# A change to a kernel

A Trainium2 kernel in raw Bass for eight cores. Each change is traced through the code before it is run; then its result is given, and at the end why.

## The inputs

From the reference program:

~~~python
kernel_name = 'mk_seq_preln_d1_jaxref_1024_004a15'
def setup_inputs(seed: int = 0):
    np.random.seed(seed)
    _w = jnp.asarray
    def _L0_attn_setup():
        import jax, jax.numpy as jnp
        import numpy as np
        key = jax.random.key(seed)
        ks = jax.random.split(key, 6)
        B, S, E, N, D = (2, 2048, 1024, 16, 64)
        x = jax.random.normal(ks[0], (B, S, E), dtype=jnp.float32)
        proj_weight = jax.random.normal(ks[1], (E, N, D), dtype=jnp.float32) / jnp.sqrt(float(E))
        attn_weight = jax.random.normal(ks[2], (N, D, D), dtype=jnp.float32) * 0.02
        value_weight = jax.random.normal(ks[3], (N, D, D), dtype=jnp.float32) * 0.02
        lim = 1.0 / np.sqrt(E)
        out_w = jax.random.uniform(ks[4], (E, E), dtype=jnp.float32, minval=-lim, maxval=lim)
        out_b = jax.random.uniform(ks[5], (E,), dtype=jnp.float32, minval=-lim, maxval=lim)
        return {'x': x, 'proj_weight': proj_weight, 'attn_weight': attn_weight, 'value_weight': value_weight, 'out_w': out_w, 'out_b': out_b}
    _L0_attn_in = _L0_attn_setup()
    def _L0_ffn_setup():
        import jax, jax.numpy as jnp
        import numpy as np
        HIDDEN = 1024
        INNER = 4096
        def _weight_quant(w):
            scale = 1.0 / jnp.clip(jnp.mean(jnp.abs(w)), 1e-05)
            wq = jnp.clip(jnp.round(w * scale), -1.0, 1.0) / scale
            return w + jax.lax.stop_gradient(wq - w)
        def _act_quant(x):
            scale = 127.0 / jnp.clip(jnp.max(jnp.abs(x), axis=-1, keepdims=True), 1e-05)
            xq = jnp.clip(jnp.round(x * scale), -128.0, 127.0) / scale
            return x + jax.lax.stop_gradient(xq - x)
        def _bitlinear(x, w):
            return jnp.einsum('bsi,oi->bso', _act_quant(x), _weight_quant(w))
        key = jax.random.key(seed)
        k0, k1, k2, k3 = jax.random.split(key, 4)
        x = jax.random.normal(k0, (4, 2048, HIDDEN), dtype=jnp.float32)
        w_gate = jax.random.normal(k1, (INNER, HIDDEN), dtype=jnp.float32) / np.sqrt(HIDDEN)
        w_up = jax.random.normal(k2, (INNER, HIDDEN), dtype=jnp.float32) / np.sqrt(HIDDEN)
        w_down = jax.random.normal(k3, (HIDDEN, INNER), dtype=jnp.float32) / np.sqrt(INNER)
        return {'x': x, 'w_gate': w_gate, 'w_up': w_up, 'w_down': w_down}
    _L0_ffn_in = _L0_ffn_setup()
    _d = {
        "L0_attn_x": _L0_attn_in["x"],
        "L0_attn_proj_weight": _L0_attn_in["proj_weight"],
        "L0_attn_attn_weight": _L0_attn_in["attn_weight"],
        "L0_attn_value_weight": _L0_attn_in["value_weight"],
        "L0_attn_out_w": _L0_attn_in["out_w"],
        "L0_attn_out_b": _L0_attn_in["out_b"],
        "L0_ffn_w_gate": _L0_ffn_in["w_gate"],
        "L0_ffn_w_up": _L0_ffn_in["w_up"],
        "L0_ffn_w_down": _L0_ffn_in["w_down"],
    }
    _x0 = _d["L0_attn_x"]
    _d["L0_attn_x"] = jax.random.normal(jax.random.fold_in(jax.random.key(seed), 1), (4, 4096, 1024), dtype=_x0.dtype)
    del _x0
    return _d
~~~

## The kernel

This version passes the check below. Parts that the changes do not touch are left out, as marked.

~~~python
import numpy as np
import concourse.bass as bass
import concourse.mybir as mybir
from concourse.bass_utils import run_bass_kernel_spmd
from contextlib import ExitStack
F32 = mybir.dt.float32
BF16 = mybir.dt.bfloat16
F8 = mybir.dt.float8e4
ALU = mybir.AluOpType
AFT = mybir.ActivationFunctionType
AX = mybir.AxisListType
M23 = 1.5 * 2.0**23
S, E = 4096, 1024
SEQ = 2048
INNER = 4096
NP = 8
NB = 8
NT = 32
NRC = 32
NBK = 32
NIT = NBK * NRC
NBT = NIT // 2
NTT = SEQ // 128
NIB = INNER // 512
NCH = 24
FIRST = ([("q", 0, k) for k in range(4)] +
         [("ws",), ("mht",), ("mhb",), ("mt", 0), ("mb", 0)])
JOB_AFTER = {}
for _p in range(1, NP):
    _jobs = [("q", _p, k) for k in range(4)] + [("mt", _p), ("mb", _p)]
    for _k, _j in enumerate(_jobs):
        JOB_AFTER[64 * (_p - 1) + 20 + 4 * _k] = _j
for _k in range(16):
    JOB_AFTER[64 * 7 + 6 + 3 * _k] = ("w", _k // 2, _k % 2)
JOB_NO = {j: i for i, j in enumerate(FIRST + [JOB_AFTER[t] for t in sorted(JOB_AFTER)])}
def stored_before(s):
    return sum(1 for u in range(s) if u % 8 >= 2 and u % 4 == s % 4)
def tile_after(s):
    if s < 0 or s % 2:
        return None
    r = 4 * (s // 8 + 1) + (s % 8) // 2
    return r if r < NT else None
TR_NO = {("x", 0): 0}
# ... lines 44 to 49 left out
def build_program():
    nc = bass.Bass("TRN2", target_bir_lowering=False)
    x_full = nc.dram_tensor("x_full", [S, E], F32, kind="ExternalInput").ap()
    pw_h = nc.dram_tensor("pw", [E, E], F32, kind="ExternalInput").ap()
    awp_h = nc.dram_tensor("awp", [8 * 128, 64], F32, kind="ExternalInput").ap()
    vwt_h = nc.dram_tensor("vwt", [8 * 128, 64], F32, kind="ExternalInput").ap()
    owT_h = nc.dram_tensor("owT", [E, E], F32, kind="ExternalInput").ap()
    ob_h = nc.dram_tensor("ob", [1, E], F32, kind="ExternalInput").ap()
    wgT_h = nc.dram_tensor("wgT", [E, INNER], F32, kind="ExternalInput").ap()
    wuT_h = nc.dram_tensor("wuT", [E, INNER], F32, kind="ExternalInput").ap()
    wdT_h = nc.dram_tensor("wdT", [INNER, E], F32, kind="ExternalInput").ap()
    id32_h = nc.dram_tensor("id32", [128, 128], F32, kind="ExternalInput").ap()
    idbf_h = nc.dram_tensor("idbf", [128, 128], BF16, kind="ExternalInput").ap()
    msk_h = nc.dram_tensor("msk", [8, 16], F32, kind="ExternalInput").ap()
    y_h = nc.dram_tensor("y", [SEQ, E], F32, kind="ExternalOutput").ap()
    h_d = nc.dram_tensor("h_d", [NP, 128, 2, S], BF16, kind="Internal").ap()
    at_d = nc.dram_tensor("at_d", [NTT, 128, NP, 2, 128], BF16, kind="Internal").ap()
    rc_d = nc.dram_tensor("rc_d", [NBK, 2, 512], F32, kind="Internal").ap()
    wgq_h = nc.dram_tensor("wgq", [128, NIB, 8, 512], F8, kind="Internal").ap()
    wuq_h = nc.dram_tensor("wuq", [128, NIB, 8, 512], F8, kind="Internal").ap()
    wdq_h = nc.dram_tensor("wdq", [128, 32, E], F8, kind="Internal").ap()
    def w_chunk(c):
        if c < 8:
            return wgT_h[c * 128:(c + 1) * 128, :]
        if c < 16:
            return wuT_h[(c - 8) * 128:(c - 7) * 128, :]
        if c < 24:
            return wdT_h[(c - 16) * 512:(c - 15) * 512, :].rearrange("(t q) n -> q t n", q=128)
        return owT_h[(c - 24) * 512:(c - 23) * 512, :].rearrange("(t q) n -> q t n", q=128)
    es = ExitStack()
    sem = lambda n: es.enter_context(nc.semaphore(n))
    def alloc(st, n, s, d):
        return st.enter_context(nc.sbuf_tensor(n, s, d))
    def psum(st, n, d=F32, w=512):
        return st.enter_context(nc.psum_tensor(n, [128, w], d))
    id32 = alloc(es, "id32s", [128, 128], F32)
    idb = alloc(es, "idb", [128, 128], BF16)
    ones32 = alloc(es, "ones32", [128, 128], F32)
# ... lines 88 to 90 left out
    asum = alloc(es, "asum", [128, 48], F32)
    asum3 = alloc(es, "asum3", [128, 3], F32)
    wbar = alloc(es, "wbar", [128, 3], F32)
    sw = alloc(es, "sw", [128, 3], F32)
    m23 = alloc(es, "m23", [128, 2], F32)
    mhp = alloc(es, "mhp", [128, NP, NB], F32)
    mh = alloc(es, "mh", [128, NP], F32)
    mhB = alloc(es, "mhB", [128, 16], F32)
    mx = alloc(es, "mx", [8, 2], F32)
    mrhs = alloc(es, "mrhs", [8, 16], F32)
    mq = alloc(es, "mq", [128, 4], F32)
# ... lines 102 to 109 left out
    raw = alloc(at, "raw", [128, 2, 4096], F32)
# ... lines 111 to 120 left out
        pw_hi = alloc(p1, "pw_hi", [128, 8, E], BF16)
        pw_lo = alloc(p1, "pw_lo", [128, 8, E], BF16)
# ... lines 123 to 140 left out
        ps = [psum(p2, f"ps{i}") for i in range(4)]
# ... lines 142 to 144 left out
        pm = psum(p2, "pm")
# ... lines 146 to 166 left out
    f_fo = alloc(ff, "f_fo", [128, 2], F32)
    f_gu = alloc(ff, "f_gu", [128, INNER], F32)
    f_wd = alloc(ff, "f_wd", [128, 32, E], F8)
    pf_g = [psum(ff, f"pf_g{i}") for i in range(2)]
    pf_u = [psum(ff, f"pf_u{i}") for i in range(2)]
    pf_t = [psum(ff, f"pf_t{i}", BF16, 1024) for i in range(2)]
    pf_d = [psum(ff, f"pf_d{i}") for i in range(2)]
    ff.close()
    def x_row(i):
        return (xr if i % 4 < 2 else xr2)[:, i % 2, :]
    d_c = sem("d_c"); v_c = sem("v_c"); d_bd = sem("d_bd"); g_bd0 = sem("g_bd0")
    g_bd = sem("g_bd")
    d_xa = [sem(f"d_xa{i}") for i in range(4)]
    d_pw = [sem(f"d_pw{i}") for i in range(8)]
    a_pw = sem("a_pw"); g_pw = sem("g_pw")
    v_var = sem("v_var"); a_std = sem("a_std"); v_ln = sem("v_ln"); a_hi = sem("a_hi")
    v_lo = sem("v_lo"); t_tr = sem("t_tr"); a_ht = sem("a_ht"); v_lt = sem("v_lt")
    t_h = sem("t_h"); a_hh = sem("a_hh"); v_hl = sem("v_hl")
    d_hs = [sem(f"d_hs{i}") for i in range(4)]
    d_raw = [sem("d_raw0"), sem("d_raw1")]; a_wa = sem("a_wa")
    v_as = sem("v_as"); v_mh = sem("v_mh"); t_ms = sem("t_ms"); v_ms = sem("v_ms")
    d_hb = [sem("d_hb0"), sem("d_hb1")]
    d_vt = [sem("d_vt0"), sem("d_vt1")]
    t_s = sem("t_s"); a_e = sem("a_e"); v_wl = sem("v_wl"); t_av = sem("t_av")
# ... lines 191 to 197 left out
    d_wg = [sem(f"d_wg{i}") for i in range(NIB)]
    d_wu = [sem(f"d_wu{i}") for i in range(NIB)]
    d_wd = [sem(f"d_wd{i}") for i in range(4)]
    f_var = sem("f_var"); f_std = sem("f_std"); f_xqd = sem("f_xqd")
    f_tr = sem("f_tr"); f_te = sem("f_te")
    f_g = sem("f_g"); f_si = sem("f_si"); f_u = sem("f_u"); f_gud = sem("f_gud")
    f_gqd = sem("f_gqd"); f_dn = sem("f_dn"); f_y = sem("f_y")
    d_y = [sem(f"d_y{i}") for i in range(4)]
    job_bank = {("q", 0, k): ps[k] for k in range(4)}
    pm_before, last = {}, None
    for j in JOB_NO:
        if j not in job_bank:
            pm_before[j] = last
            last = j
    def h_part(s, l):
        if s % 8 < 2:
            return hb[:, s % 8, l, (s // 8) * 512:(s // 8 + 1) * 512]
        return hst[:, s % 4, l, :]
    blk = es.enter_context(nc.Block())
    @blk.sync
    def _(sy):
        def load_x(r):
            if r >= 4:
                sy.wait_ge(v_ln, r - 3)
            sy.dma_start(out=xa[:, r % 4, :],
                         in_=x_full[r * 128:(r + 1) * 128, :]).then_inc(d_xa[r % 4], 16)
        sy.dma_start(out=idb[:], in_=idbf_h).then_inc(d_c, 16)
        for k in range(8):
            if k % 2 == 0:
                load_x(k // 2)
            sy.dma_start(out=raw[:, k // 4, (k % 4) * E:(k % 4 + 1) * E],
                         in_=pw_h[k * 128:(k + 1) * 128, :]).then_inc(d_pw[k], 16)
        sy.dma_start(out=id32[:], in_=id32_h).then_inc(d_c, 16)
        sy.dma_start(out=msk[:], in_=msk_h).then_inc(d_c, 16)
        sy.wait_ge(g_bd0, 1)
        for k, src in ((0, awp_h), (1, vwt_h)):
            sv = src.rearrange("(p t d) e -> t d p e", p=NP, t=2)
            for t in range(2):
                sy.dma_start(out=bdf[64 * t:64 * t + 64, k, :, 64 * t:64 * t + 64],
                             in_=sv[t]).then_inc(d_bd, 16)
        for s in range(-1, 64):
            if tile_after(s + 1) is not None:
                r = tile_after(s + 1)
                if r == 4:
                    load_x(4)
                    load_x(5)
                if r + 2 < NT:
                    load_x(r + 2)
            if s >= 8 and s % 2 == 0 and (s - 8) // 2 < NCH:
                c = (s - 8) // 2
                if c < 2:
                    sy.wait_ge(a_pw, 8)
                    sy.wait_ge(g_pw, 8)
                else:
                    sy.wait_ge(a_wa, 2 * c - 2)
                sy.dma_start(out=raw[:, c % 2, :], in_=w_chunk(c)).then_inc(d_raw[c % 2], 16)
        def load_hb(p):
            sy.dma_start(out=hb[:, p % 2], in_=h_d[p]).then_inc(d_hb[p % 2], 16)
        def turn_h(p):
            for l in range(2):
                src = hb[:, p, l, :] if p < 2 else h_d[p, :, l, :]
                sy.dma_start_transpose(out=vv[p % 2][:, l], in_=src).then_inc(d_vt[p % 2], 16)
        def load_raw(c):
            if c < 2:
                sy.wait_ge(a_wa, 48)
            elif c < NCH + 2:
                sy.wait_ge(a_tq, c - 1)
            sy.dma_start(out=raw[:, c % 2, :], in_=w_chunk(c)).then_inc(d_raw[c % 2], 16)
        sy.wait_ge(v_hl, 58)
        sy.wait_ge(v_ln, NT)
        turn_h(0)
# ... lines 269 to 334 left out
            sy.wait_ge(f_op, 2 * (i - 1))
            sy.dma_start(out=atl[:, i % 2], in_=at_d[i]).then_inc(d_atl[i % 2], 16)
    @blk.gpsimd
    def _(gp):
        gp.memset(bdf[:], 0.0)
        gp.drain().then_inc(g_bd0, 1)
        for k in range(8):
            src = raw[:, k // 4, (k % 4) * E:(k % 4 + 1) * E]
            gp.wait_ge(a_pw, k + 1)
            gp.tensor_tensor(pw_lo[:, k, :], src, pw_hi[:, k, :],
                             ALU.subtract).then_inc(g_pw, 1)
        gp.wait_ge(d_bd, 64)
        for k in range(2):
            gp.tensor_copy(bd[:, 2 * k], bdf[:, k])
        gp.drain()
        for k in range(2):
            gp.tensor_tensor(bd[:, 2 * k + 1], bdf[:, k], bd[:, 2 * k], ALU.subtract)
        gp.drain().then_inc(g_bd, 1)
        for s in range(64):
            b, p = s // 8, s % 8
            if p < 2:
                continue
            gp.wait_ge(v_hl, s + 1)
            gp.dma_start(out=h_d[p, :, :, b * 512:(b + 1) * 512],
                         in_=hst[:, s % 4]).then_inc(d_hs[s % 4], 16)
        def store_ternary(c):
            m, k = c // 8, c % 2
            gp.wait_ge(a_tq, c + 1)
            if c < 16:
                dst = (wgq_h, wuq_h)[m][:, :, c % 8, :]
                gp.dma_start(out=dst, in_=qb[:, k, :].rearrange("q (b n) -> q b n", n=512)
                             ).then_inc(o_wq[k], 16)
            else:
                t0 = 4 * (c - 16)
                gp.dma_start(out=wdq_h[:, t0:t0 + 4, :],
                             in_=qb[:, k, :].rearrange("q (b n) -> q b n", n=E)
                             ).then_inc(o_wq[k], 16)
        def split_ow(c):
            k, t0 = c % 2, 4 * (c - NCH)
            gp.wait_ge(d_raw[k], 16 * (NCH // 2 + c // 2 + 1))
            buf = raw[:, k, :].rearrange("q (t n) -> q t n", n=E)
            for t in range(4):
                for e in (0, 512):
                    gp.tensor_copy(ow_hi[:, t0 + t, e:e + 512], buf[:, t, e:e + 512])
                    gp.drain()
                    gp.tensor_tensor(ow_lo[:, t0 + t, e:e + 512], buf[:, t, e:e + 512],
                                     ow_hi[:, t0 + t, e:e + 512], ALU.subtract)
            gp.drain().then_inc(g_ow, 1)
        def x_bias(i):
            gp.wait_ge(d_x[i % 4], 16 * (i // 4 + 1))
            gp.tensor_tensor(x_row(i), x_row(i), obb[:], ALU.add).then_inc(g_xb, 1)
# ... lines 386 to 417 left out
    def _(te):
        def transpose_tile(r):
            k = r % 2
            te.wait_ge(v_lo, r + 1)
            if r >= 2:
                te.wait_ge(a_ht, r - 1)
                te.wait_ge(v_lt, r - 1)
            for c in range(8):
                te.transpose(pth[k][:, c * 128:(c + 1) * 128],
                             lhi[:, k, c * 128:(c + 1) * 128], idb[:])
            for c in range(8):
                mm = te.transpose(ptl[k][:, c * 128:(c + 1) * 128],
                                  llo[:, k, c * 128:(c + 1) * 128], idb[:])
            mm.then_inc(t_tr, 1)
        def job(kind, p=0, k=0):
            j = (kind, p, k)[:{"q": 3, "w": 3, "mt": 2, "mb": 2}.get(kind, 1)]
            if j not in job_bank:
                if pm_before[j] is not None:
                    te.wait_ge(v_ms, JOB_NO[pm_before[j]] + 1)
            elif kind == "q":
                te.wait_ge(a_ht, NT)
                te.wait_ge(v_lt, NT)
            out = job_bank.get(j, pm)
            h = hb[:, p % 2]
            if kind == "q":
                if p == 0:
                    te.wait_ge(g_bd, 1)
                    te.wait_ge(v_hl, 57)
                elif k == 0 and p >= 2:
                    te.wait_ge(d_hb[p % 2], 16 * (p // 2))
                for i, (al, hl) in enumerate(((0, 0), (0, 1), (1, 0))):
                    mm = te.matmul(out[:], bd[:, al, p, :], h[:, hl, k * 512:(k + 1) * 512],
                                   start=(i == 0), stop=(i == 2))
            elif kind == "w":
                te.wait_ge(g_ow, 2)
                for i, (vl, o) in enumerate(((2, ow_hi), (2, ow_lo), (3, ow_hi))):
                    mm = te.matmul(out[:], bd[:, vl, p, :], o[:, p, k * 512:(k + 1) * 512],
                                   start=(i == 0), stop=(i == 2))
            elif kind == "mt":
                te.wait_ge(v_ms, JOB_NO["q", p, 3] + 1)
                mm = te.transpose(pm[0:4, 0:128], mq[:], id32[:])
            elif kind == "mb":
                mm = te.matmul(pm[:, 0:8], ones32[0:4, :], mrhs[0:4, 0:8],
                               start=True, stop=True)
            elif kind == "ws":
                te.wait_ge(v_as, 1)
                mm = te.matmul(pm[:, 0:3], ones32[:], asum3[:], start=True, stop=True)
            elif kind == "mht":
                te.wait_ge(v_mh, 1)
                mm = te.transpose(pm[0:8, 0:128], mh[:], id32[:])
            else:
                mm = te.matmul(pm[:, 0:16], ones32[0:8, :], mrhs[:], start=True, stop=True)
            mm.then_inc(t_ms, 1)
        te.wait_ge(d_c, 48)
        for r in range(4):
            transpose_tile(r)
        for s in range(64):
            b, p = s // 8, s % 8
            if p == 0:
                te.wait_ge(a_ht, 4 * b + 4)
                te.wait_ge(v_lt, 4 * b + 4)
            if s >= 4:
                te.wait_ge(v_hl, s - 3)
            for j, (w, l) in enumerate(((pw_hi, lnT_hi), (pw_hi, lnT_lo), (pw_lo, lnT_hi))):
                for c in range(8):
                    if s == 0 and j == 0:
                        te.wait_ge(g_pw, c + 1)
                    mm = te.matmul(ph[s % 4][:], w[:, c, p * 128:(p + 1) * 128],
                                   l[:, b % 2, c, :], start=(j == 0 and c == 0),
                                   stop=(j == 2 and c == 7))
            mm.then_inc(t_h, 1)
            if tile_after(s) is not None:
                transpose_tile(tile_after(s))
            if 57 <= s < 61:
                job("q", 0, s - 57)
        te.wait_ge(v_hl, 64)
        for j in FIRST[4:]:
            job(*j)
        def scores(it):
            p, sc, rc = it // 128, (it // 32) % 4, it % 32
            if it % 128 == 0:
                te.wait_ge(v_ms, JOB_NO["q", p, 3] + 1)
            if it >= 2:
                te.wait_ge(a_e, 2 * (it - 1))
            h, q = hb[:, p % 2], qq[p % 2]
            for j, (hl, ql) in enumerate(((0, 0), (0, 1), (1, 0))):
                for hx in range(2):
                    mm = te.matmul(ps[2 * (it % 2) + hx][:],
                                   h[64 * hx:64 * hx + 64, hl, rc * 128:(rc + 1) * 128],
                                   q[64 * hx:64 * hx + 64, ql, sc * 512:(sc + 1) * 512],
                                   start=(j == 0), stop=(j == 2), tile_position=(64 * hx, 0))
                    if j == 2:
                        mm.then_inc(t_s, 1)
        w16 = w32.bitcast(BF16)
        def value(it, w, vl, first=False, last=False):
            n, rc, v = it // 32, it % 32, vv[(it // 128) % 2]
            for g in range(4):
                te.matmul(av[n % 2][32 * g:32 * g + 32, :], v[:, vl, rc, 32 * g:32 * g + 32],
                          w[g // 2], start=(first and rc == 0), stop=(last and rc == 31),
                          tile_position=(0, 32 * g))
        def batch(t):
# ... lines 519 to 535 left out
            for i, it in enumerate(its):
                for g, w in enumerate((whi[i][0], wl[i][0], whi[i][1], wl[i][1])):
                    mm = te.matmul(psm[32 * g:32 * g + 32, :], onesb[:], w,
                                   start=(it % 32 == 0), stop=(it % 32 == 31),
                                   tile_position=(0, 32 * g))
            mm.then_inc(t_av, 1)
        scores(0)
        scores(1)
        for t in range(NBT):
            if t + 1 < NBT:
                scores(2 * t + 2)
                scores(2 * t + 3)
            batch(t)
            if t in JOB_AFTER:
                job(*JOB_AFTER[t])
        def out_proj(i):
            te.wait_ge(d_atl[i % 2], 16 * (i // 2 + 1))
            for eh in range(2):
                if i == 0:
                    te.wait_ge(v_at, NBK - 1)
                    te.wait_ge(v_ms, len(JOB_NO))
                    te.wait_ge(g_ow, 2)
                else:
# ... lines 559 to 561 left out
                for j, (al, o) in enumerate(((0, ow_hi), (0, ow_lo), (1, ow_hi))):
                    for p in range(NP):
                        mm = te.matmul(pf_d[eh][:], atl[:, i % 2, p, al, :],
                                       o[:, p, eh * 512:(eh + 1) * 512],
                                       start=(j == 0 and p == 0), stop=(j == 2 and p == 7))
                mm.then_inc(f_op, 1)
        def x_transpose(i):
            k = TR_NO["x", i]
            te.wait_ge(f_xqd, i + 1)
            if k >= 2:
                te.wait_ge(f_te, k - 1)
            else:
                te.wait_ge(v_sm, NBK)
                te.wait_ge(v_at, NBK)
            for c in range(8):
                mm = te.transpose(pf_t[k % 2][:, c * 128:(c + 1) * 128],
                                  f_xq[:, c * 128:(c + 1) * 128], idb[:])
            mm.then_inc(f_tr, 1)
        out_proj(0)
        for i in range(NTT + 1):
# ... lines 582 to 585 left out
            if i < NTT:
                te.wait_ge(f_te, TR_NO["x", i] + 1)
                for ib in range(NIB):
# ... lines 589 to 593 left out
                    for c in range(8):
                        mm = te.matmul(pf_g[n % 2][:], f_xT[:, i % 2, c * 128:(c + 1) * 128],
                                       f_wg[:, ib, c], start=(c == 0), stop=(c == 7))
                    mm.then_inc(f_g, 1)
                    if i == 0:
                        te.wait_ge(d_wu[ib], 16)
                    if n >= 2:
                        te.wait_ge(f_gud, n - 1)
                    for c in range(8):
                        mm = te.matmul(pf_u[n % 2][:], f_xT[:, i % 2, c * 128:(c + 1) * 128],
                                       f_wu[:, ib, c], start=(c == 0), stop=(c == 7))
                    mm.then_inc(f_u, 1)
            if i + 1 < NTT:
                x_transpose(i + 1)
            if i >= 1:
                j = i - 1
                for c in range(4):
# ... lines 611 to 613 left out
                    for ic in range(8):
                        o = c * 1024 + ic * 128
                        mm = te.transpose(pf_t[k % 2][:, ic * 128:(ic + 1) * 128],
                                          f_gq[:, o:o + 128], idb[:])
                    mm.then_inc(f_tr, 1)
                for eh in range(2):
                    te.wait_ge(f_x1, 2 * min(j + 2, NTT - 1) + eh + 1)
                    if j:
                        te.wait_ge(f_y, 2 * (j - 1) + eh + 1)
                    for ic in range(32):
                        if eh == 0 and ic % 8 == 0:
                            te.wait_ge(f_te, TR_NO["g", j, ic // 8] + 1)
                            if j == 0:
                                te.wait_ge(d_wd[ic // 8], 16)
                        mm = te.matmul(pf_d[eh][:], f_gT[:, ic * 128:(ic + 1) * 128],
                                       f_wd[:, ic, eh * 512:(eh + 1) * 512],
                                       start=(ic == 0), stop=(ic == 31))
                    mm.then_inc(f_dn, 1)
    @blk.scalar
    def _(ac):
        def split_pw(k):
            ac.wait_ge(d_pw[k], 16)
            ac.copy(pw_hi[:, k, :], raw[:, k // 4, (k % 4) * E:(k % 4 + 1) * E]
                    ).then_inc(a_pw, 1)
        def std_hi(r):
            k = r % 2
            ac.wait_ge(v_var, r + 1)
            ac.activation(sd[:, k:k + 1], mv[:, k, 1:2], AFT.Sqrt, bias=eps_t[:, 0:1],
                          scale=1.0).then_inc(a_std, 1)
            ac.wait_ge(v_ln, r + 1)
            if r >= 2:
                ac.wait_ge(t_tr, r - 1)
            ac.copy(lhi[:, k, :], lnt[:, k, :]).then_inc(a_hi, 1)
        def tile_hi(r):
            b, t = r // 4, r % 4
            ac.wait_ge(t_tr, r + 1)
            ac.copy(lnT_hi[:, b % 2, :, t * 128:(t + 1) * 128],
                    pth[r % 2][:].rearrange("q (c n) -> q c n", n=128)).then_inc(a_ht, 1)
        ac.wait_ge(v_c, 1)
        for r in range(4):
            split_pw(2 * r)
            split_pw(2 * r + 1)
            std_hi(r)
            if r:
                tile_hi(r - 1)
        tile_hi(3)
        for s in range(-1, 64):
            if tile_after(s + 1) is not None:
                std_hi(tile_after(s + 1))
            if s < 0:
                continue
            ac.wait_ge(t_h, s + 1)
            if s % 8 >= 2 and stored_before(s):
                ac.wait_ge(d_hs[s % 4], 16 * stored_before(s))
            ac.copy(h_part(s, 0), ph[s % 4][:]).then_inc(a_hh, 1)
            if tile_after(s) is not None:
                tile_hi(tile_after(s))
            if 12 <= s < 60:
                u = s - 12
                c, o = u // 2, (u % 2) * 2048
                ac.wait_ge(d_raw[c % 2], 16 * (c // 2 + 1))
                buf = raw[:, c % 2, o:o + 2048]
                ac.activation(buf, buf, AFT.Abs, accum_out=asum[:, u:u + 1]).then_inc(a_wa, 1)
        for it in range(NIT):
            p, sc = it // 128, (it // 32) % 4
            for hx in range(2):
                if it % 128 == 0 and hx == 0:
                    ac.wait_ge(v_ms, JOB_NO["mb", p] + 1)
                ac.wait_ge(t_s, 2 * it + hx + 1)
                if it >= 4:
# ... lines 684 to 705 left out
        def std(i):
            ac.wait_ge(f_var, i + 1)
            ac.activation(f_c[:, 0:1], f_mv[:, 1:2], AFT.Sqrt, bias=eps_t[:, 0:1],
                          scale=1.0).then_inc(f_std, 1)
        def x_evac(i):
            k = TR_NO["x", i]
            ac.wait_ge(f_tr, k + 1)
            if i >= 2:
                ac.wait_ge(f_u, (i - 1) * NIB)
            ac.copy(f_xT[:, i % 2, :], pf_t[k % 2][:]).then_inc(f_te, 1)
        std(0)
        x_evac(0)
        for i in range(NTT + 1):
# ... lines 719 to 730 left out
            if i >= 1:
                j = i - 1
                for c in range(4):
                    k = TR_NO["g", j, c]
                    ac.wait_ge(f_tr, k + 1)
                    if j:
                        ac.wait_ge(f_dn, 2 * j)
                    ac.copy(f_gT[:, c * 1024:(c + 1) * 1024], pf_t[k % 2][:]).then_inc(f_te, 1)
    @blk.vector
    def _(v):
        v.memset(eps_t[:], 1e-5)
        v.memset(m23[:, 0:1], M23)
        v.memset(m23[:, 1:2], -M23)
        v.memset(onesb[:], 1.0)
        v.memset(ones32[:], 1.0)
        v.drain().then_inc(v_c, 1)
        def norm(r):
            k = r % 2
            v.wait_ge(d_xa[r % 4], 16 * (r // 4 + 1))
            v.bn_stats(bn[:, k, 0:6], xa[:, r % 4, 0:512])
            v.bn_stats(bn[:, k, 6:12], xa[:, r % 4, 512:1024])
            v.drain()
            v.bn_aggr(mv[:, k, :], bn[:, k, :])
            v.drain().then_inc(v_var, 1)
            v.wait_ge(a_std, r + 1)
            v.reciprocal(rs[:, k:k + 1], sd[:, k:k + 1])
            v.drain()
            if r >= 2:
                v.wait_ge(a_hi, r - 1)
            v.tensor_scalar(lnt[:, k, :], xa[:, r % 4, :], mv[:, k, 0:1], rs[:, k:k + 1],
                            ALU.subtract, ALU.mult)
            v.drain().then_inc(v_ln, 1)
        def norm_lo(r):
            k = r % 2
            v.wait_ge(a_hi, r + 1)
            if r >= 2:
                v.wait_ge(t_tr, r - 1)
            v.tensor_tensor(llo[:, k, :], lnt[:, k, :], lhi[:, k, :],
                            ALU.subtract).then_inc(v_lo, 1)
        def tile_lo(r):
            b, t = r // 4, r % 4
            v.wait_ge(t_tr, r + 1)
            v.tensor_copy(lnT_lo[:, b % 2, :, t * 128:(t + 1) * 128],
                          ptl[r % 2][:].rearrange("q (c n) -> q c n", n=128)).then_inc(v_lt, 1)
        def maxima(np_):
            v.reduce_max(mx[0:np_, :], pm[0:np_, 0:128].rearrange("q (t d) -> q t d", t=2),
                         axis=AX.X)
            v.drain()
            mr = mrhs[0:np_, 0:2 * np_].rearrange("q (j t) -> q t j", t=2)
            mk = msk[0:np_, 0:2 * np_].rearrange("q (j t) -> q t j", t=2)
            for t in range(2):
                v.tensor_scalar(mr[:, t, :], mk[:, t, :], mx[0:np_, t:t + 1], None, ALU.mult)
        def job(kind, p=0, k=0):
            j = (kind, p, k)[:{"q": 3, "w": 3, "mt": 2, "mb": 2}.get(kind, 1)]
            v.wait_ge(t_ms, JOB_NO[j] + 1)
            bank = job_bank.get(j, pm)
            if kind == "w":
                hi = ow_hi[:, p, k * 512:(k + 1) * 512]
                v.tensor_copy(hi, bank[:])
                v.drain()
                v.tensor_tensor(ow_lo[:, p, k * 512:(k + 1) * 512], bank[:], hi, ALU.subtract)
            elif kind == "q":
                hi = qq[p % 2][:, 0, k * 512:(k + 1) * 512]
                v.tensor_copy(hi, bank[:])
                v.reduce_max(mq[:, k:k + 1], bank[:], axis=AX.X, apply_absolute_value=True)
                v.drain()
                v.tensor_tensor(qq[p % 2][:, 1, k * 512:(k + 1) * 512], bank[:], hi,
                                ALU.subtract)
            elif kind == "mt":
                maxima(4)
            elif kind == "mb":
                src = pm[:, 0:8].rearrange("q (j t) -> q t j", t=2)
                to = cb[:, p % 2, :].rearrange("q (j t) -> q t j", t=2)
                for t in range(2):
                    v.tensor_scalar(to[:, t, :], src[:, t, :],
                                    mhB[:, 2 * p + t:2 * p + t + 1], None, ALU.mult)
            elif kind == "ws":
                v.tensor_scalar(wbar[:], pm[:, 0:3], 1.0 / (E * INNER), 1e-5,
                                ALU.mult, ALU.max)
                v.drain()
                v.reciprocal(sw[:], wbar[:])
            elif kind == "mht":
                maxima(8)
            else:
                v.tensor_scalar(mhB[:], pm[:, 0:16], -1.01, None, ALU.mult)
            v.drain().then_inc(v_ms, 1)
        for r in range(4):
            norm(r)
            norm_lo(r)
            if r:
                tile_lo(r - 1)
        tile_lo(3)
        for s in range(-1, 64):
            r = tile_after(s + 1)
            if r is not None:
                norm(r)
            if s >= 0:
                b, p = s // 8, s % 8
                v.wait_ge(a_hh, s + 1)
                v.reduce_max(mhp[:, p, b:b + 1], h_part(s, 0), axis=AX.X,
                             apply_absolute_value=True)
                v.tensor_tensor(h_part(s, 1), ph[s % 4][:], h_part(s, 0),
                                ALU.subtract).then_inc(v_hl, 1)
            if r is not None:
                norm_lo(r)
            if tile_after(s) is not None:
                tile_lo(tile_after(s))
            if 58 <= s < 62:
                job("q", 0, s - 58)
        v.wait_ge(a_wa, 48)
        v.reduce_sum(asum3[:], asum[:].rearrange("q (m c) -> q m c", m=3), axis=AX.X)
        v.drain().then_inc(v_as, 1)
        v.reduce_max(mh[:], mhp[:], axis=AX.X)
        v.drain().then_inc(v_mh, 1)
        for j in FIRST[4:]:
            job(*j)
        w16 = w32.bitcast(BF16)
        def low(it):
            k = it % 4
            v.wait_ge(a_e, 2 * it + 2)
            if it >= 4:
                v.wait_ge(t_av, it // 2 - 1)
            v.tensor_tensor(wlo[:, k, :], w32[:, k, :], w16[:, k, 1::2],
                            ALU.subtract).then_inc(v_wl, 1)
        def sums_out(n):
            v.wait_ge(t_av, 16 * n + 16)
            v.tensor_copy(sums[:], psm[:]).then_inc(v_sm, 1)
        def recips(n):
            v.wait_ge(d_t, 64 * (n + 1))
            tv = t16[:].rearrange("q (h l c) -> q h l c", h=2, l=2)
            rv = rcp[:].rearrange("q (h c) -> q h c", h=2)
            v.tensor_tensor(rv, tv[:, :, 0, :], tv[:, :, 1, :], ALU.add)
            v.drain()
            v.reciprocal(rcp[:], rcp[:])
            v.drain().then_inc(v_rc, 1)
        def normed(n):
            v.wait_ge(d_rb, 32 * (n + 1))
            if n:
                v.wait_ge(g_ah, n)
            v.tensor_tensor(at32[:], av[n % 2][:], rbc[:],
                            ALU.mult).then_inc(v_at, 1)
        for t in range(NBT):
            n, bt = t // 16, t % 16
            low(2 * t)
            low(2 * t + 1)
            if n and bt == 0:
                sums_out(n - 1)
            if n and bt == 3:
                recips(n - 1)
            if n and bt == 7:
                normed(n - 1)
            if t - 1 in JOB_AFTER:
                job(*JOB_AFTER[t - 1])
        def x_one(i):
            v.wait_ge(g_xb, i + 1)
            for eh in range(2):
                v.wait_ge(f_op, 2 * i + eh + 1)
                xd = x_row(i)[:, eh * 512:(eh + 1) * 512]
                v.tensor_tensor(xd, xd, pf_d[eh][:], ALU.add).then_inc(f_x1, 1)
            v.drain()
        def stats(i):
            if i:
                v.wait_ge(f_std, i)
            xt = x_row(i)
            v.bn_stats(f_bn[:, 0:6], xt[:, 0:512])
            v.bn_stats(f_bn[:, 6:12], xt[:, 512:1024])
            v.drain()
            v.bn_aggr(f_mv[:], f_bn[:])
            v.drain().then_inc(f_var, 1)
            v.tensor_scalar(f_d[:], xt, f_mv[:, 0:1], None, ALU.subtract)
            v.drain()
            v.reduce_max(f_c[:, 1:2], f_d[:], axis=AX.X, apply_absolute_value=True)
        def quant_rows(i):
# ... lines 904 to 919 left out
            if i:
                v.wait_ge(f_tr, TR_NO["x", i - 1] + 1)
            v.tensor_scalar(f_xq[:], f_d[:], -M23, None, ALU.add).then_inc(f_xqd, 1)
        def result(j):
            for eh in range(2):
                v.wait_ge(f_dn, 2 * j + eh + 1)
                xd = x_row(j)[:, eh * 512:(eh + 1) * 512]
                v.scalar_tensor_tensor(xd, pf_d[eh][:], f_fo[:, j % 2:j % 2 + 1], xd,
                                       ALU.mult, ALU.add).then_inc(f_y, 1)
        sums_out(NBK - 1)
        recips(NBK - 1)
# ... lines 931 to 934 left out
        for i in range(NTT):
# ... lines 936 to 939 left out
            for ib in range(NIB):
# ... lines 941 to 944 left out
                v.tensor_tensor(gu, f_sg[:, n % 2, :], pf_u[n % 2][:],
                                ALU.mult).then_inc(f_gud, 1)
                v.drain()
                v.reduce_max(f_mx[:, ib:ib + 1], gu, axis=AX.X, apply_absolute_value=True)
# ... lines 949 to 995 left out
    id32 = np.eye(128, dtype=np.float32)
# ... lines 997 to 1012 left out
~~~

## The check

Each version is built for the chip and then run in the instruction-level simulator with its race detector on. The run must end, and the outputs must be finite and agree with the reference within bounds. A version can fail by a data race, a semaphore race, a deadlock, NaN or inf, wrong values, a read of memory that it has not written, or a refusal by the build. The simulator fills memory that was never written with NaN and refuses most reads of bytes that still belong to an earlier tile.

## Change 1, to the kernel above

~~~diff
--- before.py
+++ after.py
@@ -24,8 +24,8 @@
 NIB = INNER // 512
 NCH = 24
 FIRST = ([("q", 0, k) for k in range(4)] +
-         [("ws",), ("mht",), ("mhb",), ("mt", 0), ("mb", 0)])
-JOB_AFTER = {}
+         [("mht", 0), ("mhb", 0), ("mt", 0), ("ws",), ("mb", 0)])
+JOB_AFTER = {1: ("mht", 1), 3: ("mhb", 1)}
 for _p in range(1, NP):
     _jobs = [("q", _p, k) for k in range(4)] + [("mt", _p), ("mb", _p)]
     for _k, _j in enumerate(_jobs):
@@ -174,10 +174,10 @@
     ff.close()
     def x_row(i):
         return (xr if i % 4 < 2 else xr2)[:, i % 2, :]
-    d_c = sem("d_c"); v_c = sem("v_c"); d_bd = sem("d_bd"); g_bd0 = sem("g_bd0")
+    d_id = sem("d_id"); d_c = sem("d_c"); v_c = sem("v_c"); d_bd = sem("d_bd"); g_bd0 = sem("g_bd0")
     g_bd = sem("g_bd")
     d_xa = [sem(f"d_xa{i}") for i in range(4)]
-    d_pw = [sem(f"d_pw{i}") for i in range(8)]
+    d_pw = [sem(f"d_pw{i}") for i in range(16)]
     a_pw = sem("a_pw"); g_pw = sem("g_pw")
     v_var = sem("v_var"); a_std = sem("a_std"); v_ln = sem("v_ln"); a_hi = sem("a_hi")
     v_lo = sem("v_lo"); t_tr = sem("t_tr"); a_ht = sem("a_ht"); v_lt = sem("v_lt")
@@ -204,6 +204,8 @@
     f_gqd = sem("f_gqd"); f_dn = sem("f_dn"); f_y = sem("f_y")
     d_y = [sem(f"d_y{i}") for i in range(4)]
     job_bank = {("q", 0, k): ps[k] for k in range(4)}
+    job_bank.update({("mht", 0): ps[0], ("mhb", 0): ps[1], ("mt", 0): ps[2], ("ws",): ps[0],
+                     ("mb", 0): ps[3]})
     pm_before, last = {}, None
     for j in JOB_NO:
         if j not in job_bank:
@@ -221,12 +223,13 @@
                 sy.wait_ge(v_ln, r - 3)
             sy.dma_start(out=xa[:, r % 4, :],
                          in_=x_full[r * 128:(r + 1) * 128, :]).then_inc(d_xa[r % 4], 16)
-        sy.dma_start(out=idb[:], in_=idbf_h).then_inc(d_c, 16)
-        for k in range(8):
-            if k % 2 == 0:
-                load_x(k // 2)
-            sy.dma_start(out=raw[:, k // 4, (k % 4) * E:(k % 4 + 1) * E],
-                         in_=pw_h[k * 128:(k + 1) * 128, :]).then_inc(d_pw[k], 16)
+        sy.dma_start(out=idb[:], in_=idbf_h).then_inc(d_id, 16)
+        for r in range(4):
+            load_x(r)
+        for o in (0, 512):
+            for k in range(8):
+                sy.dma_start(out=raw[:, k // 4, (k % 4) * E + o:(k % 4) * E + o + 512],
+                             in_=pw_h[k * 128:(k + 1) * 128, o:o + 512]).then_inc(d_pw[k + o // 64], 16)
         sy.dma_start(out=id32[:], in_=id32_h).then_inc(d_c, 16)
         sy.dma_start(out=msk[:], in_=msk_h).then_inc(d_c, 16)
         sy.wait_ge(g_bd0, 1)
@@ -246,8 +249,8 @@
             if s >= 8 and s % 2 == 0 and (s - 8) // 2 < NCH:
                 c = (s - 8) // 2
                 if c < 2:
-                    sy.wait_ge(a_pw, 8)
-                    sy.wait_ge(g_pw, 8)
+                    sy.wait_ge(a_pw, 16)
+                    sy.wait_ge(g_pw, 16)
                 else:
                     sy.wait_ge(a_wa, 2 * c - 2)
                 sy.dma_start(out=raw[:, c % 2, :], in_=w_chunk(c)).then_inc(d_raw[c % 2], 16)
@@ -338,11 +341,12 @@
     def _(gp):
         gp.memset(bdf[:], 0.0)
         gp.drain().then_inc(g_bd0, 1)
-        for k in range(8):
-            src = raw[:, k // 4, (k % 4) * E:(k % 4 + 1) * E]
-            gp.wait_ge(a_pw, k + 1)
-            gp.tensor_tensor(pw_lo[:, k, :], src, pw_hi[:, k, :],
-                             ALU.subtract).then_inc(g_pw, 1)
+        for u in range(16):
+            k, o = u % 8, (u // 8) * 512
+            gp.wait_ge(a_pw, u + 1)
+            gp.tensor_tensor(pw_lo[:, k, o:o + 512],
+                             raw[:, k // 4, (k % 4) * E + o:(k % 4) * E + o + 512],
+                             pw_hi[:, k, o:o + 512], ALU.subtract).then_inc(g_pw, 1)
         gp.wait_ge(d_bd, 64)
         for k in range(2):
             gp.tensor_copy(bd[:, 2 * k], bdf[:, k])
@@ -430,19 +434,21 @@
                                   llo[:, k, c * 128:(c + 1) * 128], idb[:])
             mm.then_inc(t_tr, 1)
         def job(kind, p=0, k=0):
-            j = (kind, p, k)[:{"q": 3, "w": 3, "mt": 2, "mb": 2}.get(kind, 1)]
+            j = (kind, p, k)[:{"ws": 1, "q": 3, "w": 3}.get(kind, 2)]
             if j not in job_bank:
                 if pm_before[j] is not None:
                     te.wait_ge(v_ms, JOB_NO[pm_before[j]] + 1)
             elif kind == "q":
                 te.wait_ge(a_ht, NT)
                 te.wait_ge(v_lt, NT)
+            elif kind != "ws":
+                te.wait_ge(v_ms, JOB_NO[j])
             out = job_bank.get(j, pm)
             h = hb[:, p % 2]
             if kind == "q":
                 if p == 0:
                     te.wait_ge(g_bd, 1)
-                    te.wait_ge(v_hl, 57)
+                    te.wait_ge(v_hl, 25)
                 elif k == 0 and p >= 2:
                     te.wait_ge(d_hb[p % 2], 16 * (p // 2))
                 for i, (al, hl) in enumerate(((0, 0), (0, 1), (1, 0))):
@@ -455,20 +461,20 @@
                                    start=(i == 0), stop=(i == 2))
             elif kind == "mt":
                 te.wait_ge(v_ms, JOB_NO["q", p, 3] + 1)
-                mm = te.transpose(pm[0:4, 0:128], mq[:], id32[:])
+                mm = te.transpose(out[0:4, 0:128], mq[:], id32[:])
             elif kind == "mb":
-                mm = te.matmul(pm[:, 0:8], ones32[0:4, :], mrhs[0:4, 0:8],
+                mm = te.matmul(out[:, 0:8], ones32[0:4, :], mrhs[0:4, 0:8],
                                start=True, stop=True)
             elif kind == "ws":
                 te.wait_ge(v_as, 1)
-                mm = te.matmul(pm[:, 0:3], ones32[:], asum3[:], start=True, stop=True)
+                mm = te.matmul(out[:, 0:3], ones32[:], asum3[:], start=True, stop=True)
             elif kind == "mht":
-                te.wait_ge(v_mh, 1)
-                mm = te.transpose(pm[0:8, 0:128], mh[:], id32[:])
+                te.wait_ge(v_mh, p + 1)
+                mm = te.transpose(out[0:8, 0:128], mh[:], id32[:])
             else:
-                mm = te.matmul(pm[:, 0:16], ones32[0:8, :], mrhs[:], start=True, stop=True)
+                mm = te.matmul(out[:, 0:16], ones32[0:8, :], mrhs[:], start=True, stop=True)
             mm.then_inc(t_ms, 1)
-        te.wait_ge(d_c, 48)
+        te.wait_ge(d_id, 16)
         for r in range(4):
             transpose_tile(r)
         for s in range(64):
@@ -481,22 +487,33 @@
             for j, (w, l) in enumerate(((pw_hi, lnT_hi), (pw_hi, lnT_lo), (pw_lo, lnT_hi))):
                 for c in range(8):
                     if s == 0 and j == 0:
+                        te.wait_ge(a_pw, c + 1)
+                    if s == 0 and j == 2:
                         te.wait_ge(g_pw, c + 1)
+                    if s == 4 and j == 0 and c == 0:
+                        te.wait_ge(g_pw, 16)
                     mm = te.matmul(ph[s % 4][:], w[:, c, p * 128:(p + 1) * 128],
                                    l[:, b % 2, c, :], start=(j == 0 and c == 0),
                                    stop=(j == 2 and c == 7))
             mm.then_inc(t_h, 1)
             if tile_after(s) is not None:
                 transpose_tile(tile_after(s))
-            if 57 <= s < 61:
-                job("q", 0, s - 57)
-        te.wait_ge(v_hl, 64)
-        for j in FIRST[4:]:
-            job(*j)
+            if 55 <= s < 59:
+                job("q", 0, s - 55)
+            elif s == 59:
+                te.wait_ge(d_c, 32)
+                job("mht", 0)
+            elif s == 60:
+                job("mhb", 0)
+            elif s == 61:
+                job("mt", 0)
+                job("ws")
+            elif s == 62:
+                job("mb", 0)
         def scores(it):
             p, sc, rc = it // 128, (it // 32) % 4, it % 32
             if it % 128 == 0:
-                te.wait_ge(v_ms, JOB_NO["q", p, 3] + 1)
+                te.wait_ge(v_ms, JOB_NO["q", p, 3] + 1 if p else JOB_NO["mb", 0] + 1)
             if it >= 2:
                 te.wait_ge(a_e, 2 * (it - 1))
             h, q = hb[:, p % 2], qq[p % 2]
@@ -541,6 +558,7 @@
             mm.then_inc(t_av, 1)
         scores(0)
         scores(1)
+        te.wait_ge(v_hl, 64)
         for t in range(NBT):
             if t + 1 < NBT:
                 scores(2 * t + 2)
@@ -631,10 +649,11 @@
                     mm.then_inc(f_dn, 1)
     @blk.scalar
     def _(ac):
-        def split_pw(k):
-            ac.wait_ge(d_pw[k], 16)
-            ac.copy(pw_hi[:, k, :], raw[:, k // 4, (k % 4) * E:(k % 4 + 1) * E]
-                    ).then_inc(a_pw, 1)
+        def split_pw(u):
+            k, o = u % 8, (u // 8) * 512
+            ac.wait_ge(d_pw[u], 16)
+            ac.copy(pw_hi[:, k, o:o + 512],
+                    raw[:, k // 4, (k % 4) * E + o:(k % 4) * E + o + 512]).then_inc(a_pw, 1)
         def std_hi(r):
             k = r % 2
             ac.wait_ge(v_var, r + 1)
@@ -651,9 +670,10 @@
                     pth[r % 2][:].rearrange("q (c n) -> q c n", n=128)).then_inc(a_ht, 1)
         ac.wait_ge(v_c, 1)
         for r in range(4):
-            split_pw(2 * r)
-            split_pw(2 * r + 1)
             std_hi(r)
+            if r >= 2:
+                for u in range(4 * r - 8, 4 * r - 4):
+                    split_pw(u)
             if r:
                 tile_hi(r - 1)
         tile_hi(3)
@@ -668,6 +688,9 @@
             ac.copy(h_part(s, 0), ph[s % 4][:]).then_inc(a_hh, 1)
             if tile_after(s) is not None:
                 tile_hi(tile_after(s))
+            if s < 2:
+                for u in range(4 * s + 8, 4 * s + 12):
+                    split_pw(u)
             if 12 <= s < 60:
                 u = s - 12
                 c, o = u // 2, (u % 2) * 2048
@@ -743,8 +766,9 @@
         v.memset(m23[:, 1:2], -M23)
         v.memset(onesb[:], 1.0)
         v.memset(ones32[:], 1.0)
+        v.memset(mhp[:], 0.0)
         v.drain().then_inc(v_c, 1)
-        def norm(r):
+        def moments(r):
             k = r % 2
             v.wait_ge(d_xa[r % 4], 16 * (r // 4 + 1))
             v.bn_stats(bn[:, k, 0:6], xa[:, r % 4, 0:512])
@@ -752,6 +776,8 @@
             v.drain()
             v.bn_aggr(mv[:, k, :], bn[:, k, :])
             v.drain().then_inc(v_var, 1)
+        def norm(r):
+            k = r % 2
             v.wait_ge(a_std, r + 1)
             v.reciprocal(rs[:, k:k + 1], sd[:, k:k + 1])
             v.drain()
@@ -760,6 +786,9 @@
             v.tensor_scalar(lnt[:, k, :], xa[:, r % 4, :], mv[:, k, 0:1], rs[:, k:k + 1],
                             ALU.subtract, ALU.mult)
             v.drain().then_inc(v_ln, 1)
+        def max_h():
+            v.reduce_max(mh[:], mhp[:], axis=AX.X)
+            v.drain().then_inc(v_mh, 1)
         def norm_lo(r):
             k = r % 2
             v.wait_ge(a_hi, r + 1)
@@ -772,8 +801,8 @@
             v.wait_ge(t_tr, r + 1)
             v.tensor_copy(lnT_lo[:, b % 2, :, t * 128:(t + 1) * 128],
                           ptl[r % 2][:].rearrange("q (c n) -> q c n", n=128)).then_inc(v_lt, 1)
-        def maxima(np_):
-            v.reduce_max(mx[0:np_, :], pm[0:np_, 0:128].rearrange("q (t d) -> q t d", t=2),
+        def maxima(np_, bank):
+            v.reduce_max(mx[0:np_, :], bank[0:np_, 0:128].rearrange("q (t d) -> q t d", t=2),
                          axis=AX.X)
             v.drain()
             mr = mrhs[0:np_, 0:2 * np_].rearrange("q (j t) -> q t j", t=2)
@@ -781,7 +810,7 @@
             for t in range(2):
                 v.tensor_scalar(mr[:, t, :], mk[:, t, :], mx[0:np_, t:t + 1], None, ALU.mult)
         def job(kind, p=0, k=0):
-            j = (kind, p, k)[:{"q": 3, "w": 3, "mt": 2, "mb": 2}.get(kind, 1)]
+            j = (kind, p, k)[:{"ws": 1, "q": 3, "w": 3}.get(kind, 2)]
             v.wait_ge(t_ms, JOB_NO[j] + 1)
             bank = job_bank.get(j, pm)
             if kind == "w":
@@ -797,33 +826,51 @@
                 v.tensor_tensor(qq[p % 2][:, 1, k * 512:(k + 1) * 512], bank[:], hi,
                                 ALU.subtract)
             elif kind == "mt":
-                maxima(4)
+                maxima(4, bank)
             elif kind == "mb":
-                src = pm[:, 0:8].rearrange("q (j t) -> q t j", t=2)
+                src = bank[:, 0:8].rearrange("q (j t) -> q t j", t=2)
                 to = cb[:, p % 2, :].rearrange("q (j t) -> q t j", t=2)
                 for t in range(2):
                     v.tensor_scalar(to[:, t, :], src[:, t, :],
                                     mhB[:, 2 * p + t:2 * p + t + 1], None, ALU.mult)
             elif kind == "ws":
-                v.tensor_scalar(wbar[:], pm[:, 0:3], 1.0 / (E * INNER), 1e-5,
+                v.tensor_scalar(wbar[:], bank[:, 0:3], 1.0 / (E * INNER), 1e-5,
                                 ALU.mult, ALU.max)
                 v.drain()
                 v.reciprocal(sw[:], wbar[:])
             elif kind == "mht":
-                maxima(8)
+                maxima(8, bank)
             else:
-                v.tensor_scalar(mhB[:], pm[:, 0:16], -1.01, None, ALU.mult)
+                v.tensor_scalar(mhB[:], bank[:, 0:16], -1.01, None, ALU.mult)
             v.drain().then_inc(v_ms, 1)
+        moments(0)
+        norm(0)
         for r in range(4):
-            norm(r)
+            if r < 3:
+                moments(r + 1)
             norm_lo(r)
+            if r < 3:
+                norm(r + 1)
             if r:
                 tile_lo(r - 1)
         tile_lo(3)
         for s in range(-1, 64):
             r = tile_after(s + 1)
             if r is not None:
+                moments(r)
                 norm(r)
+            if s == 60:
+                job("mht", 0)
+            elif s == 61:
+                v.wait_ge(a_wa, 48)
+                v.reduce_sum(asum3[:], asum[:].rearrange("q (m c) -> q m c", m=3), axis=AX.X)
+                v.drain().then_inc(v_as, 1)
+                job("mhb", 0)
+            elif s == 62:
+                job("mt", 0)
+                job("ws")
+            elif s == 63:
+                job("mb", 0)
             if s >= 0:
                 b, p = s // 8, s % 8
                 v.wait_ge(a_hh, s + 1)
@@ -835,15 +882,10 @@
                 norm_lo(r)
             if tile_after(s) is not None:
                 tile_lo(tile_after(s))
-            if 58 <= s < 62:
-                job("q", 0, s - 58)
-        v.wait_ge(a_wa, 48)
-        v.reduce_sum(asum3[:], asum[:].rearrange("q (m c) -> q m c", m=3), axis=AX.X)
-        v.drain().then_inc(v_as, 1)
-        v.reduce_max(mh[:], mhp[:], axis=AX.X)
-        v.drain().then_inc(v_mh, 1)
-        for j in FIRST[4:]:
-            job(*j)
+            if 56 <= s < 60:
+                job("q", 0, s - 56)
+            if s == 59:
+                max_h()
         w16 = w32.bitcast(BF16)
         def low(it):
             k = it % 4
@@ -873,6 +915,8 @@
             n, bt = t // 16, t % 16
             low(2 * t)
             low(2 * t + 1)
+            if t == 0:
+                max_h()
             if n and bt == 0:
                 sums_out(n - 1)
             if n and bt == 3:
~~~

### Trace

1. The hunks, in order.
   - FIRST and JOB_AFTER: job order and keys; ("mht",1) and ("mhb",1) are added after t=1 and t=3.
   - Semaphores: d_id is added and d_pw grows to 16.
   - job_bank: ps[0..3] for the p=0 statistics jobs.
   - Sync: x tiles load first, pw loads in half-rows, idb counts on d_id, and raw reuse waits for 16.
   - GpSimd: 16 half subtractions.
   - PE: new waits a_pw, g_pw and d_c 32; q jobs from s=55; jobs at s=59..62; the v_hl 64 wait moves behind scores(1).
   - ACT: split_pw in halves, the last eight at s=0 and 1.
   - Vector: mhp memset, moments/norm split, max_h twice, jobs inside the s loop, banks passed in.

2. Job numbers. q0..q3 are 0..3, mht0 4, mhb0 5, mt0 6, ws 7, mb0 8, mht1 9, mhb1 10, then the pair-1 jobs from t=20. `(kind, p, k)[:{"ws": 1, "q": 3, "w": 3}.get(kind, 2)]` gives these same keys on both engines. The first job on pm is ("mht",1), whose pm_before is None.

3. Does the halved pw arrive in time? ACT splits u=0..3 at r=2, 4..7 at r=3, 8..11 at s=0 and 12..15 at s=1. PE at s=0 waits `te.wait_ge(a_pw, c + 1)` for pw_hi and g_pw for pw_lo. s=0..3 read columns 0..511, the first half. s=4 reads column 512 and waits g_pw 16, which implies a_pw 16. ACT at s=1 needs only t_h 2, so nothing cycles. The raw reload waits for 16 on both semaphores, so every reader of raw has finished.

4. The moments/norm pipeline. Vector runs moments 0, norm 0, moments 1, norm_lo 0, norm 1, moments 2, norm_lo 1, norm 2, tile_lo 0. ACT runs std_hi 0, std_hi 1, tile_hi 0, std_hi 2. norm(1) waits a_std 2, which ACT posts once v_var is 2. PE tile 2 waits a_ht 1 and v_lt 1; tile_lo(0) comes after norm(2), which needs a_std 3, posted after tile_hi(0). tile_hi(0) needs t_tr 1, from v_lo 1. No cycle. moments(2) overwrites mv slot 0 after norm(0) drained. lnt slot 0 is rewritten in norm(2) behind drains that follow norm_lo(0). Closed.

5. Early q jobs. ps can share banks with pth/ptl, and q waits `a_ht, NT` and `v_lt, NT`. tile_after(54)=31, so both counts are reached at s=54, and PE asks first at s=55. The largest hb block that q reads is k=3, written at s=24, covered by v_hl 25. Vector consumes at s=56..59.

6. Jobs at s=59..63, run by hand.
   - PE after s=59: d_c 32, v_ms 4, v_mh 1. Vector posts v_ms 4 and then v_mh 1 at the end of s=59, needing only a_hh 60.
   - Vector at s=60 consumes mht0 (t_ms 5), so v_ms is 5. PE after s=60 issues mhb0 on v_ms 5.
   - Vector at s=61 waits a_wa 48, which ACT reaches at s=59, posts v_as and consumes mhb0.
   - PE after s=61 does mt0 at v_ms 6, then ws on v_as. ws reuses ps[0], whose reader mht0 is done by v_ms 5.
   - Vector at s=62 takes t_ms 7 and 8. PE after s=62 does mb0 at v_ms 8. Vector at s=63 takes t_ms 9.
   PE's h matmul at s waits v_hl s-3, always behind these. No deadlock.

7. Values. At s=59 mh holds full maxima for pair 0, whose last block was s=56. Pairs 4..7 lack block 7, but the memset makes unwritten columns zero, and mb0 uses only mhB[:, 0:2]. mhb1 rewrites all of mhB at t=4, before ("mb",1). mrhs is overwritten by mt0 only after mhb0's t_ms 6. msk arrived, since PE waited d_c 32 before mht0. Values hold if the second max_h sees all of mhp.

8. PSUM and SBUF handover. scores(0) waits v_ms 9, after every read of ps by the jobs. av, psm and pm are written after v_hl 64. ACT's first exp follows its own s=63 copy, hence t_h 64, so PE is done with its phase-one operands. The SBUF layout of the phase buffers, and parts of batch, kernel, out_proj and quant_rows, are left out, so no overlay is judged here.

9. Is max_h at s=59 ordered behind the mhp writes? At s=59 Vector does reduce_max into mhp, the subtraction, then job q3, which ends `v.drain().then_inc(v_ms, 1)`. max_h follows that drain. The memset was drained before v_c. This call is sound.

10. Is max_h at t=0 ordered the same way? At s=63 the order is `job("mb", 0)` with its drain, then `v.reduce_max(mhp[:, p, b:b + 1], ...)` writing mhp[:, 7, 7], then the tensor_tensor that posts v_hl 64. No job and no drain follows. Next are low(0), low(1), then `v.reduce_max(mh[:], mhp[:], axis=AX.X)`, which reads that column. The removed tail had `v.reduce_sum(asum3...)` and `v.drain().then_inc(v_as, 1)` at this place; the reduce_sum moved to s=61 and took the drain with it.

11. Could low's waits order it indirectly? low(1) waits a_e 4. a_e comes from exps on scores(0) and scores(1), which need v_ms 9, and v_ms 9 is posted before the s=63 reduce_max. `te.wait_ge(v_hl, 64)` stands after scores(1), so a_e 4 never depends on v_hl 64. ACT's t_h 64 and own copy say nothing of Vector's reduce_max. No semaphore chain covers the write.

12. Does engine order alone suffice? The Trainium skill's Vector page says the implicit pipeline flush does not make a same-engine read-after-write safe, and that a semaphore or one intervening Vector op removes the staleness measured on silicon. Three operations intervene here, so a chip would probably read the right byte. The detector looks for ordering, however, and neither a wait that covers the write nor a drain separates the pair. Each printed Vector read-after-write elsewhere has a drain or a wait.

13. Remaining places. mh rewritten at t=0 follows PE's mht0 read through t_ms 5. PE's mht1 waits v_mh 2, posted at that drain. mhb1 waits v_ms 10, from Vector at t=2, which needs only scores already issued. Transposes into ps[..] slices are fp32 to fp32, as on pm. These are clean.

14. Weighing. Counts, banks and values all close; the one open place is mhp[:, 7, 7] written at s=63 and read by the second max_h with neither a drain nor a wait that covers the write between. The pair has the same instruction order on every schedule. The forecast is a data race on mhp at the start of the attention phase; the doubt is whether three intervening instructions satisfy the detector.

Verdict before the run: it fails with a data race (chance of passing: 36 in 100).

### Result

The version failed with a data race.

~~~text
RaceCondition: Single-core race (core 0)
READ(mhp) without proper synchronization with prior op WRITE(mhp) which is DVE instruction #382, but this READ is only synchronized with DVE instructions through #381.
Prior Instruction I-42983 : DVE TensorReduce out=[dt.float32@mhp_set+63:[[64, 128], [1, 1]]] in=[dt.bfloat16@hst_set+3072:[[4096, 128], [1, 512]]] op=AluOpType.max axis=AxisListType.X apply_absolute_value=True 
Current Instruction I-42989 : DVE TensorReduce out=[dt.float32@mh_set:[[8, 128], [1, 8]]] in=[dt.float32@mhp_set:[[64, 128], [8, 8], [1, 8]]] op=AluOpType.max axis=AxisListType.X 
~~~

## Trying a fix

Step 10 found this fault. DVE #382 (I-42983), output mhp_set+63, writes mhp[:, 7, 7] at s=63. I-42989 is the max_h read at t=0, synchronized only through #381. A drain directly before that max_h orders the one pair left bare.

~~~diff
--- before.py
+++ after.py
@@ -917,4 +917,5 @@
             low(2 * t + 1)
             if t == 0:
+                v.drain()
                 max_h()
             if n and bt == 0:
~~~

The drain stands after the last write to mhp and before the second max_h reads it, so v_mh 2 is posted over complete maxima. It waits only for earlier Vector work, adds no count and cannot close a cycle. The remaining risk is a later fault hidden by this one, in the pm jobs at t=1 and t=3 or in left-out lines; the printed waits for those jobs hold, so passing is likely. Chance of passing: 86 in 100.

The patched version passed the check.

The pass confirms that `v.drain()` before the `max_h()` at `t == 0` is the order that was missing; the patched version was not run on a chip. The patch cures the fault and leaves the `max_h()` at `s == 59`, already behind a drain, as it was. The printed lines show no other place to mend.

## Why change 1 failed

The deciding rule comes from the message and the patched version's pass: on Vector, same-engine order does not order a read after a write for the detector; a drain or a wait has to. In the passing kernel the `v.drain().then_inc(v_as, 1)` after the asum3 reduction stood between the last `mhp` write and the `mh` reduction. On a chip harm is unlikely but was not tested: three Vector instructions stand between the pair, and the page measured one intervening op removing the staleness.

The trace in hindsight. Steps 10 and 11 decided it: the moved drain, and the proof that `a_e` 4 reaches back only to `v_ms` 9, ahead of the write. Step 12 kept the page's intervening-op finding in view and still looked for a drain or a semaphore.

Step 12's sentence "Each printed Vector read-after-write elsewhere has a drain or a wait" holds for the pairs printed whole; the reader of `f_c[:, 1:2]`, written last in `stats`, is in left-out lines and is not judged. Three times the trace says "only" wrongly, without harm to its conclusions. In step 3, ACT at `s == 1` also runs `std_hi(5)`, which waits for `v_var` 6 and `v_ln` 6, and `split_pw` waits for `d_pw`; in step 6, Vector at `s == 59` also needs `t_ms` 4 for `job("q", 0, 3)`; in step 13, Vector at `t == 2` needs more than the scores: `low(4)` and `low(5)` wait for `t_av` 1 from `batch(0)`, and `job("mht", 1)` waits for `t_ms` 10. PE issues both before `mhb1`. None of these waits closes a cycle.

The result settles the doubt of step 14: three intervening instructions do not satisfy the detector. Step 8 left overlays unjudged; the patched version's pass reports no fault there.

To carry over. When a reduction is moved or called a second time on the Vector engine, find the drain or semaphore between it and the last write of each input column, especially if a neighbouring block's drain moved away.
